# A change to a kernel

A Trainium2 kernel in Tile for eight cores. Each change is traced through the code before it is run; then its result is given, and at the end why.

## The inputs

From the reference program:

~~~python
kernel_name = 'mk_prb_d1_jaxref_r8_a50ee6'
~~~

The reference program's inputs, by name, type and shape, before any split over the cores:

~~~text
L0_attn_x: bfloat16 [4, 512, 128]
L0_attn_ln1_g: bfloat16 [128]
L0_attn_ln1_b: bfloat16 [128]
L0_attn_ln2_g: bfloat16 [128]
L0_attn_ln2_b: bfloat16 [128]
L0_attn_W_qkv: bfloat16 [128, 384]
L0_attn_W_O: bfloat16 [128, 128]
L0_attn_b_O: bfloat16 [128]
L0_attn_W_ug: bfloat16 [128, 256]
L0_attn_b_ug: bfloat16 [256]
L0_attn_B_w: bfloat16 [128, 128]
L0_attn_A: bfloat16 [128]
L0_attn_C_w: bfloat16 [128, 128]
L0_attn_mlp_W1: bfloat16 [128, 512]
L0_attn_mlp_b1: bfloat16 [512]
L0_attn_mlp_W2: bfloat16 [512, 128]
L0_attn_mlp_b2: bfloat16 [128]
L0_ffn_router_ln_w: bfloat16 [128]
L0_ffn_router_ln_b: bfloat16 [128]
L0_ffn_router_w: bfloat16 [128, 8]
L0_ffn_router_b: bfloat16 [8]
L0_ffn_exp_ln_w: bfloat16 [8, 128]
L0_ffn_exp_ln_b: bfloat16 [8, 128]
L0_ffn_w1: bfloat16 [8, 128, 512]
L0_ffn_b1: bfloat16 [8, 512]
L0_ffn_w2: bfloat16 [8, 512, 128]
L0_ffn_b2: bfloat16 [8, 128]
L0_ffn_out_ln_w: bfloat16 [128]
L0_ffn_out_ln_b: bfloat16 [128]
~~~

## The kernel

This version passes the check below. Lines that stand in the diff are not repeated here, as marked.

~~~python
import numpy as np
import ml_dtypes
import concourse.bass as bass
from concourse import mybir
A = mybir.ActivationFunctionType
ALU = mybir.AluOpType
AX = mybir.AxisListType
# ... lines 8 to 13 stand in the diff
    return {"L0_attn_x": (("core_a", "core_b"), None, None)}
def _tables():
    c = np.arange(128)
    ident = np.eye(128, dtype=np.float32)
    qsel = (c[:, None] % 32 == c[None, :] % 32).astype(np.float32)
# ... lines 19 to 26 stand in the diff
    m = np.where(band, 0.0, NEG).astype(np.float32)
    m0 = np.where(band & (kk >= 32), 0.0, NEG).astype(np.float32)
    dyn = np.zeros((2, 128, 514), np.float32)
    for h in range(2):
# ... lines 31 to 195 stand in the diff
            PE.matmul(Sg[g][:], qsel[gs, :], dyn[gs, 0:512], start=True, stop=False, tile_position=(32 * g, 0))
        for b in range(8):
# ... lines 198 to 368 stand in the diff
            DVE.bn_stats(st3[:, t, :], acc[:, t, :])
            DVE.bn_aggr(mv3[:, t, :], st3[:, t, :])
# ... lines 371 to 384 stand in the diff
        DVE.tensor_tensor(fin[:], f[:], s3[:], op=ALU.add)
        every = T([128, 8, 256], BF, "every")
        with tc.collective(replica_groups=[list(range(8))], shared_outs=[every[:]], sems=1) as cc:
# ... lines 388 to 394 stand in the diff
~~~

## The check

Each version is built for the chip and then run in the instruction-level simulator with its race detector on. The run must end, and the outputs must be finite and agree with the reference within bounds. A version can fail by a data race, a semaphore race, a deadlock, NaN or inf, wrong values, a read of memory that it has not written, or a refusal by the build. The simulator fills memory that was never written with NaN and refuses most reads of bytes that still belong to an earlier tile. Tile gives a tile its slot at its first write; tiles of one tag take their slots in the order in which the code first writes them, while other ready work may be reordered; a deadlock over slots is found when the kernel is built.

## Change 1, to the kernel above

~~~diff
--- before.py
+++ after.py
@@ -8,6 +8,7 @@
 BF = mybir.dt.bfloat16
 F32 = mybir.dt.float32
 U32 = mybir.dt.uint32
+ET = mybir.EngineType
 EPS = 1e-5
 NEG = -1.0e30
 def input_shard_spec():
@@ -19,8 +20,8 @@
     hmask = ((c[:, None] // 8) % 4 == np.arange(4)[None, :]).astype(np.float32)
     iota = np.tile(np.arange(8, dtype=np.float32)[None, :], (128, 1))
     j = np.arange(512)
-    sel = (c[:, None] % 32 == 2 * (j[None, :] // 128) + (j[None, :] % 128) // 64).astype(np.float32)
-    cst = np.concatenate([ident, qsel, hmask, iota, sel], axis=1)
+    sel = -(c[:, None] % 32 == 2 * (j[None, :] // 128) + (j[None, :] % 128) // 64).astype(np.float32)
+    cst = np.concatenate([qsel, hmask, iota, sel], axis=1)
     q = c[:, None] % 32
     kk = np.arange(64)[None, :]
     band = (kk > q) & (kk <= q + 32)
@@ -31,165 +32,160 @@
         for b in range(8):
             dyn[h, :, b * 64:(b + 1) * 64] = m0 if (h == 0 and b == 0) else m
         dyn[h, :, 512] = float(h)
-    return cst.astype(ml_dtypes.bfloat16), dyn.astype(ml_dtypes.bfloat16)
+    bf = ml_dtypes.bfloat16
+    return ident.astype(bf), cst.astype(bf), dyn.astype(bf)
 def kernel(tc, ins, outs):
     nc = tc.nc
     I = {k.replace("L0_", ""): v for k, v in ins.items()}
     out = outs[0]
-    cst_np, dyn_np = _tables()
+    id_np, cst_np, dyn_np = _tables()
+    id_d = nc.inline_tensor(id_np, name="id_tab")
     cst_d = nc.inline_tensor(cst_np, name="cst_tab")
     dyn_d = nc.inline_tensor(dyn_np, name="dyn_tab")
-    PE, ACT, DVE, POOL = nc.tensor, nc.scalar, nc.vector, nc.gpsimd
-    with tc.sbuf_pool(name="sb", bufs=1) as sb, tc.psum_pool(name="ps", bufs=1) as ps:
+    PE, ACT, DVE, POOL, SP = nc.tensor, nc.scalar, nc.vector, nc.gpsimd, nc.sync
+    with tc.sbuf_pool(name="sb", bufs=1) as sb, tc.psum_pool(name="ps", bufs=1) as ps, \
+            tc.manual_schedule(engines={ET.PE, ET.Activation, ET.DVE, ET.Pool, ET.SP}):
         def T(shape, dt, name):
             return sb.tile(shape, dt, name=name)
-        pid = nc.sync.partition_id()
+        def bank(tag, bufs, shape=(128, 512), dt=F32, name=None):
+            return ps.tile(list(shape), dt, tag=tag, bufs=bufs, name=name or tag)
+        def vrow(k):
+            return I[k].rearrange("(a d) -> a d", a=1)
+        pid = SP.partition_id()
         half = pid % 2
-        ACT.preload_act_table_set("natural_log_exp_and_others")
+        x0 = I["attn_x"][0]
         x_t = T([128, 4, 128], BF, "x_t")
-        x0 = I["attn_x"][0]
-        nc.sync.dma_start(out=x_t[:, 2:4, :], in_=x0[bass.ds(half * 256, 256), :].rearrange("(a p) d -> p a d", p=128))
-        nc.sync.dma_start(out=x_t[:, 0:2, :], in_=x0[0:256, :].rearrange("(a p) d -> p a d", p=128))
-        cst = T([128, 780], BF, "cst")
-        nc.scalar.dma_start(out=cst[:], in_=cst_d[:, :])
-        ident = cst[:, 0:128]
-        qsel = cst[:, 128:256]
-        sel = cst[:, 268:780]
-        rows = T([128, 128], BF, "rows")
-        POOL.memset(rows[:], 0.0)
-        R = {}
-        r = 0
-        def addrow(name, ap, n, eng, width=128):
-            nonlocal r
-            R[name] = r
-            eng.dma_start(out=rows[r:r + n, 0:width], in_=ap)
-            r += n
-        v1 = lambda k: I[k].rearrange("(a d) -> a d", a=1)
-        addrow("ln1_g", v1("attn_ln1_g"), 1, nc.scalar)
-        addrow("ln1_b", v1("attn_ln1_b"), 1, nc.scalar)
+        ident = T([128, 128], BF, "ident")
+        rows1 = T([2, 128], BF, "rows1")
+        cst = T([128, 652], BF, "cst")
+        ACT.dma_start(out=x_t[:, 0:2, :], in_=x0[0:256, :].rearrange("(p a) d -> p a d", a=2))
+        ACT.dma_start(out=ident[:], in_=id_d[:, :])
+        ACT.dma_start(out=rows1[0:1, :], in_=vrow("attn_ln1_g"))
+        ACT.dma_start(out=rows1[1:2, :], in_=vrow("attn_ln1_b"))
+        SP.dma_start(out=x_t[:, 2:4, :], in_=x0[bass.ds(half * 256, 256), :].rearrange("(p a) d -> p a d", a=2))
         wqkv = T([128, 384], BF, "wqkv")
-        nc.sync.dma_start(out=wqkv[:], in_=I["attn_W_qkv"][:, :])
+        SP.dma_start(out=wqkv[:], in_=I["attn_W_qkv"][:, :])
+        SP.dma_start(out=cst[:], in_=cst_d[:, :])
+        dyn = T([128, 514], BF, "dyn")
+        SP.dma_start(out=dyn[:], in_=dyn_d[bass.ds(half, 1), :, :].rearrange("a p f -> p (a f)"))
         wug = T([128, 256], BF, "wug")
-        nc.sync.dma_start(out=wug[:], in_=I["attn_W_ug"][:, :])
+        SP.dma_start(out=wug[:], in_=I["attn_W_ug"][:, :])
         bw = T([128, 128], BF, "bw")
-        nc.scalar.dma_start(out=bw[:], in_=I["attn_B_w"][:, :])
-        addrow("A", v1("attn_A"), 1, nc.gpsimd)
-        addrow("b_ug", I["attn_b_ug"].rearrange("(a d) -> a d", d=128), 2, nc.gpsimd)
-        addrow("rlw", v1("ffn_router_ln_w"), 1, nc.gpsimd)
-        addrow("rlb", v1("ffn_router_ln_b"), 1, nc.gpsimd)
-        addrow("ew", I["ffn_exp_ln_w"][:, :], 8, nc.gpsimd)
-        addrow("eb", I["ffn_exp_ln_b"][:, :], 8, nc.gpsimd)
-        addrow("b1", I["ffn_b1"].rearrange("e (c i) -> (e c) i", i=128), 32, nc.gpsimd)
-        addrow("rb", v1("ffn_router_b"), 1, nc.gpsimd, width=8)
-        dyn = T([128, 514], BF, "dyn")
-        nc.sync.dma_start(out=dyn[:], in_=dyn_d[bass.ds(half, 1), :, :].rearrange("a p f -> p (a f)"))
-        rw_b = T([128, 8], BF, "rw_b")
-        nc.scalar.dma_start(out=rw_b[:], in_=I["ffn_router_w"][:, :])
+        SP.dma_start(out=bw[:], in_=I["attn_B_w"][:, :])
         w1 = T([128, 8, 512], BF, "w1")
         w2 = T([128, 8, 4, 128], BF, "w2")
         w1v = I["ffn_w1"].rearrange("e h i -> h e i")
-        w2v = I["ffn_w2"].rearrange("e (c i) h -> i e c h", i=128)
-        nc.sync.dma_start(out=w1[:, 0:2, :], in_=w1v[:, 0:2, :])
-        nc.sync.dma_start(out=w2[:, 0:2], in_=w2v[:, 0:2])
+        w2v = I["ffn_w2"].rearrange("e (p c) h -> p e c h", c=4)
+        SP.dma_start(out=w1[:, 0:2, :], in_=w1v[:, 0:2, :])
+        rw_b = T([128, 8], BF, "rw_b")
+        SP.dma_start(out=rw_b[:], in_=I["ffn_router_w"][:, :])
+        SP.dma_start(out=w2[:, 0:2], in_=w2v[:, 0:2])
         wo = T([128, 128], BF, "wo")
-        nc.sync.dma_start(out=wo[:], in_=I["attn_W_O"][:, :])
+        SP.dma_start(out=wo[:], in_=I["attn_W_O"][:, :])
         cw = T([128, 128], BF, "cw")
-        nc.sync.dma_start(out=cw[:], in_=I["attn_C_w"][:, :])
-        addrow("ln2_g", v1("attn_ln2_g"), 1, nc.gpsimd)
-        addrow("ln2_b", v1("attn_ln2_b"), 1, nc.gpsimd)
-        addrow("b_O", v1("attn_b_O"), 1, nc.gpsimd)
-        addrow("mb2", v1("attn_mlp_b2"), 1, nc.gpsimd)
-        addrow("mb1", I["attn_mlp_b1"].rearrange("(c i) -> c i", i=128), 4, nc.gpsimd)
-        b2t = T([8, 128], BF, "b2t")
-        nc.gpsimd.dma_start(out=b2t[:], in_=I["ffn_b2"][:, :])
+        SP.dma_start(out=cw[:], in_=I["attn_C_w"][:, :])
         for e in range(2, 8, 2):
-            nc.sync.dma_start(out=w1[:, e:e + 2, :], in_=w1v[:, e:e + 2, :])
-            nc.sync.dma_start(out=w2[:, e:e + 2], in_=w2v[:, e:e + 2])
-        mw1 = T([128, 512], BF, "mw1")
-        nc.sync.dma_start(out=mw1[:], in_=I["attn_mlp_W1"][:, :])
-        mw2 = T([128, 4, 128], BF, "mw2")
-        nc.sync.dma_start(out=mw2[:], in_=I["attn_mlp_W2"].rearrange("(c i) h -> i c h", i=128))
+            SP.dma_start(out=w1[:, e:e + 2, :], in_=w1v[:, e:e + 2, :])
+            SP.dma_start(out=w2[:, e:e + 2], in_=w2v[:, e:e + 2])
+            if e == 2:
+                mw1 = T([128, 512], BF, "mw1")
+                SP.dma_start(out=mw1[:], in_=I["attn_mlp_W1"][:, :])
+                mw2 = T([128, 4, 128], BF, "mw2")
+                SP.dma_start(out=mw2[:], in_=I["attn_mlp_W2"].rearrange("(p c) h -> p c h", c=4))
         owb = T([128, 2, 128], BF, "owb")
-        nc.sync.dma_start(out=owb[:, 0, :], in_=v1("ffn_out_ln_w").to_broadcast([128, 128]))
-        nc.sync.dma_start(out=owb[:, 1, :], in_=v1("ffn_out_ln_b").to_broadcast([128, 128]))
-        NR = r
-        def bank(tag, bufs, shape=(128, 512), dt=F32, name=None):
-            return ps.tile(list(shape), dt, tag=tag, bufs=bufs, name=name or tag)
-        cf = T([128, 12], F32, "cf")
-        DVE.tensor_copy(cf[:], cst[:, 256:268])
-        hmask, iota = cf[:, 0:4], cf[:, 4:12]
+        SP.dma_start(out=owb[:, 0, :], in_=vrow("ffn_out_ln_w").to_broadcast([128, 128]))
+        SP.dma_start(out=owb[:, 1, :], in_=vrow("ffn_out_ln_b").to_broadcast([128, 128]))
+        rowsB = T([21, 128], BF, "rowsB")
+        rowsC = T([5, 128], BF, "rowsC")
+        RB = dict(rlw=0, rlb=1, A=2, b_ug=3, ew=5, eb=13)
+        RC = dict(ln2_g=0, ln2_b=1, b_O=2, mb2=3, rb=4)
+        POOL.dma_start(out=rowsB[0:1, :], in_=vrow("ffn_router_ln_w"))
+        POOL.dma_start(out=rowsB[1:2, :], in_=vrow("ffn_router_ln_b"))
+        POOL.dma_start(out=rowsB[5:13, :], in_=I["ffn_exp_ln_w"][:, :])
+        POOL.dma_start(out=rowsB[13:21, :], in_=I["ffn_exp_ln_b"][:, :])
+        POOL.dma_start(out=rowsB[2:3, :], in_=vrow("attn_A"))
+        POOL.dma_start(out=rowsB[3:5, :], in_=I["attn_b_ug"].rearrange("(a d) -> a d", d=128))
+        b1r = T([8, 512], BF, "b1r")
         epst = T([128, 4], F32, "epst")
         DVE.memset(epst[:, 0:1], EPS)
         DVE.memset(epst[:, 1:2], EPS * EPS)
         DVE.memset(epst[:, 2:4], -0.5)
+        DVE.memset(rowsC[:], 0.0)
+        ones = T([1, 256], BF, "ones")
+        DVE.memset(ones[:], 1.0)
+        mx = T([128, 4, 32], BF, "mx")
+        DVE.memset(mx[:], 0.0)
+        va = T([128, 4, 16, 9], BF, "va")
+        POOL.memset(va[:], 1.0)
         st = T([128, 4, 6], F32, "st")
         mv = T([128, 4, 2], F32, "mv")
         rA = T([128, 4], F32, "rA")
         r1 = T([128, 2], F32, "r1")
-        for h in (1, 0):
+        xhf = T([128, 2, 128], F32, "xhf")
+        xhb = T([128, 2, 128], BF, "xhb")
+        def stats(h):
             for t in (2 * h, 2 * h + 1):
                 DVE.bn_stats(st[:, t, :], x_t[:, t, :])
                 DVE.bn_aggr(mv[:, t, :], st[:, t, :])
             lnv = T([128, 2], F32, f"lnv{h}")
             ACT.activation(lnv[:], mv[:, 2 * h:2 * h + 2, 1], A.Ln, scale=1.0 + EPS, bias=epst[:, 1:2])
             ACT.activation(rA[:, 2 * h:2 * h + 2], lnv[:], A.Exp, scale=-0.5)
+        stats(0)
+        identf = T([128, 128], F32, "identf")
+        POOL.tensor_copy(identf[:], ident[:])
+        for t in (1, 0):
+            DVE.tensor_scalar(xhb[:, t, :], x_t[:, t, :], mv[:, t, 0:1], rA[:, t:t + 1], op0=ALU.subtract, op1=ALU.mult)
+        stats(1)
         lnv1 = T([128, 2], F32, "lnv1")
         ACT.activation(lnv1[:], mv[:, 2:4, 1], A.Ln, scale=1.0, bias=epst[:, 0:1])
         ACT.activation(r1[:], lnv1[:], A.Exp, scale=-0.5)
-        colp = bank("m", 2, (128, 128), BF, "colp")
-        PE.transpose(colp[:], rows[:], ident)
-        cols = T([128, 128], F32, "cols")
-        DVE.tensor_copy(cols[:], colp[:])
-        def col(name, j=0):
-            return cols[:, R[name] + j:R[name] + j + 1]
-        xhf = T([128, 2, 128], F32, "xhf")
-        xhb = T([128, 2, 128], BF, "xhb")
-        identf = T([128, 128], F32, "identf")
-        POOL.tensor_copy(identf[:], ident)
+        colp = bank("m", 2, (128, 2), BF, "colp")
+        PE.transpose(colp[:], rows1[:], ident[0:2, 0:2])
+        xTp = bank("a", 4, (128, 2, 128), BF, "xTp")
+        for t in (1, 0):
+            PE.transpose(xTp[:, t, :], xhb[:, t, :], ident[:])
+        xTo = bank("a", 4, (128, 2, 128), F32, "xTo")
         for t in range(2):
             DVE.tensor_scalar(xhf[:, t, :], x_t[:, 2 + t, :], mv[:, 2 + t, 0:1], rA[:, 2 + t:3 + t], op0=ALU.subtract, op1=ALU.mult)
-        for t in range(2):
-            DVE.tensor_scalar(xhb[:, t, :], x_t[:, t, :], mv[:, t, 0:1], rA[:, t:t + 1], op0=ALU.subtract, op1=ALU.mult)
-        xn = T([128, 2, 128], BF, "xn")
-        for t in range(2):
-            POOL.tensor_scalar(xn[:, t, :], x_t[:, 2 + t, :], mv[:, 2 + t, 0:1], r1[:, t:t + 1], op0=ALU.subtract, op1=ALU.mult)
-        xTo = bank("m", 2, (128, 256), F32, "xTo")
-        for t in range(2):
-            PE.transpose(xTo[:, t * 128:(t + 1) * 128], xhf[:, t, :], identf[:])
-        xTp = bank("m", 2, (128, 256), BF, "xTp")
-        for t in range(2):
-            PE.transpose(xTp[:, t * 128:(t + 1) * 128], xhb[:, t, :], ident)
+            PE.transpose(xTo[:, t, :], xhf[:, t, :], identf[:])
+        cols1 = T([128, 2], F32, "cols1")
+        DVE.tensor_copy(cols1[:], colp[:])
         xa = T([128, 512], BF, "xa")
-        DVE.tensor_scalar(xa[:, 256:512], xTo[:], col("ln1_g"), col("ln1_b"), op0=ALU.mult, op1=ALU.add)
-        DVE.tensor_scalar(xa[:, 0:256], xTp[:], col("ln1_g"), col("ln1_b"), op0=ALU.mult, op1=ALU.add)
-        xr = T([128, 256], F32, "xr")
-        DVE.tensor_scalar(xr[:], xTo[:], col("rlw"), col("rlb"), op0=ALU.mult, op1=ALU.add)
+        nat = lambda ap: ap.rearrange("p (q a) -> p a q", a=2)
+        DVE.tensor_scalar(nat(xa[:, 0:256]), xTp[:], cols1[:, 0:1], cols1[:, 1:2], op0=ALU.mult, op1=ALU.add)
+        DVE.tensor_scalar(nat(xa[:, 256:512]), xTo[:], cols1[:, 0:1], cols1[:, 1:2], op0=ALU.mult, op1=ALU.add)
         xhT = T([128, 256], BF, "xhT")
-        ACT.copy(xhT[:], xTo[:])
+        ACT.copy(xhT[:], xTo[:].rearrange("p a q -> p (a q)"))
         qp = bank("a", 4, (128, 256), F32, "qp")
         PE.matmul(qp[:], wqkv[:, 0:128], xa[:, 256:512], start=True, stop=True)
         kp = bank("a", 4, (128, 288), F32, "kp")
         PE.matmul(kp[:], wqkv[:, 128:256], xa[:, 224:512], start=True, stop=True)
-        vp = bank("a", 4, (128, 4, 128), F32, "vp")
+        colBp = bank("m", 2, (128, 21), BF, "colBp")
+        PE.transpose(colBp[:], rowsB[0:21, :], ident[0:21, 0:21])
+        cf = T([128, 12], F32, "cf")
+        POOL.tensor_copy(cf[:], cst[:, 128:140])
+        hmask, iota = cf[:, 0:4], cf[:, 4:12]
+        qsel = cst[:, 0:128]
+        sel = cst[:, 140:652]
+        qe = T([128, 8, 4, 32], BF, "qe")
+        qv = qp[:].rearrange("p (b q) -> p b q", q=32)
+        kT = T([128, 288], BF, "kT")
+        for h4 in (0, 1):
+            ACT.mul(qe[:, :, h4, :], qv, hmask[:, h4:h4 + 1])
+        for h4 in (2, 3):
+            DVE.tensor_scalar(qe[:, :, h4, :], qv, hmask[:, h4:h4 + 1], None, op0=ALU.mult)
+        DVE.tensor_copy(kT[:], kp[:])
+        vp = bank("m", 2, (128, 4, 128), F32, "vp")
         for b in range(8):
             c0 = (b % 2) * 64
             PE.matmul(vp[c0:c0 + 64, b // 2, :], xa[:, 224 + 32 * b:288 + 32 * b], wqkv[:, 256:384], start=True, stop=True, tile_position=(0, c0))
-        qe = T([128, 8, 4, 32], BF, "qe")
-        for h4 in range(4):
-            o = qe[:, :, h4, :]
-            i = qp[:].rearrange("p (b q) -> p b q", q=32)
-            if h4 % 2 == 0:
-                ACT.mul(o, i, hmask[:, h4:h4 + 1])
-            else:
-                DVE.tensor_scalar(o, i, hmask[:, h4:h4 + 1], None, op0=ALU.mult)
-        kT = T([128, 288], BF, "kT")
-        DVE.tensor_copy(kT[:], kp[:])
-        va = T([128, 4, 16, 9], BF, "va")
-        POOL.memset(va[:], 1.0)
-        for p in range(4):
-            ACT.copy(va[:, p, :, 0:8], vp[:, p, :].rearrange("p (h d) -> p h d", d=8))
-        mx = T([128, 4, 32], BF, "mx")
-        POOL.memset(mx[:], 0.0)
+        cols = T([128, 21], F32, "cols")
+        DVE.tensor_copy(cols[:], colBp[:])
+        def col(name, j=0):
+            return cols[:, RB[name] + j:RB[name] + j + 1]
+        xr = T([128, 256], F32, "xr")
+        DVE.tensor_scalar(xr[:], xTo[:].rearrange("p a q -> p (a q)"), col("rlw"), col("rlb"), op0=ALU.mult, op1=ALU.add)
+        ACT.copy(va[:, :, :, 0:8], vp[:].rearrange("p b (h d) -> p b h d", d=8))
         Sg = [bank("a", 4, (128, 512), F32, f"S{g}") for g in range(4)]
         for g in range(4):
             gs = slice(32 * g, 32 * g + 32)
@@ -198,171 +194,208 @@
             for g in range(4):
                 gs = slice(32 * g, 32 * g + 32)
                 PE.matmul(Sg[g][:, b * 64:(b + 1) * 64], qe[gs, b, :, :].rearrange("p h q -> p (h q)"), kT[gs, b * 32:b * 32 + 64], start=False, stop=(b == 7), tile_position=(32 * g, 0))
-        for g in range(4):
-            DVE.tensor_reduce(mx[:, g, 0:8], Sg[g][:].rearrange("p (b k) -> p b k", k=64), axis=AX.X, op=ALU.max)
-        mxp = bank("m", 2, (128, 128), BF, "mxp")
-        PE.transpose(mxp[:], mx[:].rearrange("p g c -> p (g c)"), ident)
-        nmx = T([128, 128], BF, "nmx")
-        DVE.tensor_scalar(nmx[:], mxp[:], -1.0, None, op0=ALU.mult)
+        POOL.dma_start(out=b1r[:], in_=I["ffn_b1"][:, :])
+        wdr = T([128, 128], BF, "wdr")
+        POOL.tensor_tensor(wdr[:], bw[:], wug[:, 0:128], op=ALU.add)
+        rwf = T([128, 8], F32, "rwf")
+        POOL.tensor_copy(rwf[:], rw_b[:])
+        flag = T([128, 1], F32, "flag")
+        POOL.tensor_copy(flag[:], dyn[:, 512:513])
+        POOL.dma_start(out=rowsC[4:5, 0:8], in_=vrow("ffn_router_b"))
+        xes, hes = {}, {}
+        def prep(e):
+            xe = sb.tile([128, 256], BF, tag="xe", bufs=3, name=f"xe{e}")
+            POOL.tensor_scalar(xe[:], xhT[:], col("ew", e), col("eb", e), op0=ALU.mult, op1=ALU.add)
+            hes[e] = sb.tile([128, 4, 256], BF, tag="he", bufs=8, name=f"he{e}")
+            xes[e] = xe
+        def up(e, j):
+            hp = bank("h", 2, (128, 2, 256), F32, "hp")
+            for c in range(2):
+                cc = 2 * j + c
+                PE.matmul(hp[:, c, :], b1r[0:8, cc::4], ident[0:8, e:e + 1].to_broadcast([8, 256]), start=True, stop=False)
+                PE.matmul(hp[:, c, :], w1[:, e, cc::4], xes[e][:], start=False, stop=True)
+            ACT.activation(hes[e][:, 2 * j:2 * j + 2, :], hp[:], A.Gelu)
+        prep(0)
+        prep(1)
+        ib = lambda n, r: ident[0:n, r:r + 1].to_broadcast([n, 128])
+        dp = bank("m", 2, (128, 512), F32, "dp")
+        PE.matmul(dp[:], wdr[:], xa[:], start=True, stop=False)
+        PE.matmul(dp[:], rowsB[0:21, :], ident[0:21, RB["b_ug"]:RB["b_ug"] + 1].to_broadcast([21, 512]), start=False, stop=True)
+        lp = bank("m", 2, (128, 2, 8), F32, "lp")
+        for t in range(2):
+            PE.matmul(lp[:, t, :], xr[:, t * 128:(t + 1) * 128], rwf[:], start=True, stop=False)
+            PE.matmul(lp[:, t, :], ib(5, RC["rb"]), rowsC[:, 0:8], start=False, stop=True)
+        up(0, 0)
+        up(0, 1)
         pT = T([128, 4, 4, 128], BF, "pT")
-        Tg = [bank("a", 4, (128, 4, 128), F32, f"ST{g}") for g in range(4)]
+        mxT = T([128, 128], BF, "mxT")
+        mxp = bank("h", 2, (128, 128), F32, "mxp")
+        Tg = []
         for g in range(4):
             gs = slice(32 * g, 32 * g + 32)
+            DVE.tensor_reduce(mx[:, g, 0:8], Sg[g][:].rearrange("p (b k) -> p b k", k=64), axis=AX.X, op=ALU.max)
+            PE.matmul(mxp[gs, :], mx[:, g, :], ident[:], start=True, stop=True, tile_position=(0, 32 * g))
+            Tg.append(bank("a", 4, (128, 4, 128), F32, f"ST{g}"))
             for p in range(4):
                 PE.matmul(Tg[g][:, p, :], dyn[gs, p * 128:(p + 1) * 128], qsel[gs, :], start=(p == 0), stop=False, tile_position=(32 * g, 0))
-        for b in range(8):
-            for g in range(4):
-                gs = slice(32 * g, 32 * g + 32)
+            for b in range(8):
                 c0 = (b % 2) * 64
                 PE.matmul(Tg[g][c0:c0 + 64, b // 2, :], kT[gs, b * 32:b * 32 + 64], qe[gs, b, :, :].rearrange("p h q -> p (h q)"), start=False, stop=False, tile_position=(32 * g, c0))
-        for p in range(4):
-            for g in range(4):
-                gs = slice(32 * g, 32 * g + 32)
-                PE.matmul(Tg[g][:, p, :], sel[gs, p * 128:(p + 1) * 128], nmx[gs, :], start=False, stop=(p == 3), tile_position=(32 * g, 0))
+            DVE.tensor_copy(mxT[gs, :], mxp[gs, :])
+            for p in range(4):
+                PE.matmul(Tg[g][:, p, :], sel[gs, p * 128:(p + 1) * 128], mxT[gs, :], start=False, stop=(p == 3), tile_position=(32 * g, 0))
+            ACT.activation(pT[:, g, :, :], Tg[g][:], A.Exp, scale=float(8 ** -0.5))
+        sT0 = T([128, 256], F32, "sT0")
+        s0 = T([128, 1], F32, "s0")
+        sT = T([128, 256], BF, "sT")
+        DVE.tensor_tensor_scan(sT0[:], col("A").to_broadcast([128, 256]), dp[:, 0:256], 0.0, op0=ALU.mult, op1=ALU.add)
+        DVE.tensor_scalar(s0[:], sT0[:, 255:256], flag[:], None, op0=ALU.mult)
+        DVE.tensor_tensor_scan(sT[:], col("A").to_broadcast([128, 256]), dp[:, 256:512], s0[:], op0=ALU.mult, op1=ALU.add)
+        ov = bank("a", 4, (128, 2, 16, 9), F32, "ov")
         for g in range(4):
-            ACT.activation(pT[:, g, :, :], Tg[g][:], A.Exp, scale=float(8 ** -0.5))
-        ov = bank("a", 4, (128, 2, 16, 9), F32, "ov")
-        for b in range(8):
-            rs = slice((b % 2) * 64, (b % 2) * 64 + 64)
-            cp = (b % 4) * 32
-            for h in range(16):
-                g, h4 = h // 4, h % 4
-                PE.matmul(ov[cp:cp + 32, b // 4, h, :], pT[rs, g, b // 2, h4 * 32:h4 * 32 + 32], va[rs, b // 2, h, :], start=True, stop=True, tile_position=((b % 2) * 64, cp))
+            for h4 in range(4):
+                for b in range(8):
+                    rs = slice((b % 2) * 64, (b % 2) * 64 + 64)
+                    cp = (b % 4) * 32
+                    h = 4 * g + h4
+                    PE.matmul(ov[cp:cp + 32, b // 4, h, :], pT[rs, g, b // 2, h4 * 32:h4 * 32 + 32], va[rs, b // 2, h, :], start=True, stop=True, tile_position=((b % 2) * 64, cp))
+        lg = T([128, 2, 8], F32, "lg")
+        DVE.tensor_copy(lg[:], lp[:])
+        m8 = T([128, 2, 8], F32, "m8")
+        i8 = T([128, 2, 8], U32, "i8")
+        for t in range(2):
+            DVE.max(m8[:, t, :], lg[:, t, :])
+            DVE.max_index(i8[:, t, :], m8[:, t, :], lg[:, t, :])
+        gp = bank("m", 2, (128, 2, 128), F32, "gp")
+        for t in range(2):
+            PE.matmul(gp[:, t, :], xa[:, 256 + t:512:2], wug[:, 128:256], start=True, stop=False)
+            PE.matmul(gp[:, t, :], ib(21, RB["b_ug"] + 1), rowsB[0:21, :], start=False, stop=True)
+        dm = T([128, 2], F32, "dm")
+        POOL.tensor_tensor(dm[:], m8[:, :, 0], m8[:, :, 1], op=ALU.subtract)
+        idf = T([128, 2, 2], F32, "idf")
+        POOL.tensor_copy(idf[:], i8[:, :, 0:2])
+        tg = T([128, 2], F32, "tg")
+        ACT.activation(tg[:], dm[:], A.Tanh, scale=0.5)
+        th = T([128, 2, 128], F32, "th")
+        ACT.activation(th[:], gp[:], A.Tanh, scale=0.5)
         rec = T([128, 2, 16], F32, "rec")
         DVE.reciprocal(rec[:], ov[:, :, :, 8])
         ob = T([128, 2, 128], BF, "ob")
+        oTp = bank("m", 2, (128, 256), BF, "oTp")
         for t in range(2):
             DVE.tensor_tensor(ob[:, t, :].rearrange("p (h d) -> p h d", d=8), ov[:, t, :, 0:8], rec[:, t, :].unsqueeze(2).to_broadcast([128, 16, 8]), op=ALU.mult)
-        oTp = bank("m", 2, (128, 256), BF, "oTp")
-        for t in range(2):
-            PE.transpose(oTp[:, t * 128:(t + 1) * 128], ob[:, t, :], ident)
+            PE.transpose(oTp[:, t * 128:(t + 1) * 128], ob[:, t, :], ident[:])
         oT = T([128, 256], BF, "oT")
         DVE.tensor_copy(oT[:], oTp[:])
-        wdr = T([128, 128], BF, "wdr")
-        POOL.tensor_tensor(wdr[:], bw[:], wug[:, 0:128], op=ALU.add)
-        dp = bank("m", 2, (128, 512), F32, "dp")
-        PE.matmul(dp[:], wdr[:], xa[:], start=True, stop=True)
-        dr = T([128, 512], F32, "dr")
-        flag = T([128, 1], F32, "flag")
-        POOL.tensor_copy(flag[:], dyn[:, 512:513])
-        DVE.tensor_scalar(dr[:, 0:256], dp[:, 0:256], col("b_ug"), flag[:], op0=ALU.add, op1=ALU.mult)
-        DVE.tensor_scalar(dr[:, 256:512], dp[:, 256:512], col("b_ug"), None, op0=ALU.add)
-        sT = T([128, 512], BF, "sT")
-        DVE.tensor_tensor_scan(sT[:], col("A").to_broadcast([128, 512]), dr[:], 0.0, op0=ALU.mult, op1=ALU.add)
-        gp = bank("m", 2, (128, 2, 128), F32, "gp")
-        ib = lambda name, j=0: ident[0:NR, R[name] + j:R[name] + j + 1].to_broadcast([NR, 128])
-        for t in range(2):
-            PE.matmul(gp[:, t, :], xa[:, 256 + t * 128:384 + t * 128], wug[:, 128:256], start=True, stop=False)
-            PE.matmul(gp[:, t, :], ib("b_ug", 1), rows[0:NR, :], start=False, stop=True)
-        ACT.preload_act_table_set("gelu_and_others")
-        th = T([128, 2, 128], F32, "th")
-        ACT.activation(th[:], gp[:], A.Tanh, scale=0.5)
+        xn = T([128, 2, 128], BF, "xn")
+        for t in range(2):
+            POOL.tensor_scalar(xn[:, t, :], x_t[:, 2 + t, :], mv[:, 2 + t, 0:1], r1[:, t:t + 1], op0=ALU.subtract, op1=ALU.mult)
+        POOL.dma_start(out=rowsC[0:1, :], in_=vrow("attn_ln2_g"))
+        POOL.dma_start(out=rowsC[1:2, :], in_=vrow("attn_ln2_b"))
+        POOL.dma_start(out=rowsC[2:3, :], in_=vrow("attn_b_O"))
+        POOL.dma_start(out=rowsC[3:4, :], in_=vrow("attn_mlp_b2"))
+        mb1r = T([1, 512], BF, "mb1r")
+        POOL.dma_start(out=mb1r[:], in_=vrow("attn_mlp_b1"))
+        b2t = T([8, 128], BF, "b2t")
+        POOL.dma_start(out=b2t[:], in_=I["ffn_b2"][:, :])
+        prep(2)
         woc = T([128, 2, 2, 128], BF, "woc")
         POOL.tensor_scalar(woc[:, 0, 0, :], wo[:], 0.5, None, op0=ALU.mult)
         POOL.tensor_scalar(woc[:, 0, 1, :], wo[:], 0.5, None, op0=ALU.mult)
         POOL.tensor_scalar(woc[:, 1, 0, :], cw[:], 0.5, None, op0=ALU.mult)
         POOL.tensor_scalar(woc[:, 1, 1, :], cw[:], -0.5, None, op0=ALU.mult)
-        halfid = T([128, 1], BF, "halfid")
-        POOL.tensor_scalar(halfid[:], ident[:, R["b_O"]:R["b_O"] + 1], 0.5, None, op0=ALU.mult)
-        pm = bank("a", 4, (128, 2, 2, 128), F32, "pm")
-        for t in range(2):
-            ts = slice(t * 128, (t + 1) * 128)
-            o2 = pm[:, t, :, :].rearrange("p a d -> p (a d)")
-            PE.matmul(o2, sT[:, 256 + t * 128:384 + t * 128], woc[:, 1].rearrange("p a d -> p (a d)"), start=True, stop=False)
-            PE.matmul(pm[:, t, :, :], halfid[0:NR, :].to_broadcast([NR, 128]), rows[0:NR, :].unsqueeze(1).to_broadcast([NR, 2, 128]), start=False, stop=False)
-            PE.matmul(pm[:, t, 0, :], ident, xn[:, t, :], start=False, stop=False)
-            PE.matmul(o2, oT[:, ts], woc[:, 0].rearrange("p a d -> p (a d)"), start=False, stop=True)
+        halfid = T([5, 1], BF, "halfid")
+        POOL.tensor_scalar(halfid[:], ident[0:5, RC["b_O"]:RC["b_O"] + 1], 0.5, None, op0=ALU.mult)
+        gw = T([128, 2, 2], F32, "gw")
+        POOL.tensor_scalar(gw[:, :, 0], tg[:], 0.5, 0.5, op0=ALU.mult, op1=ALU.add)
+        POOL.tensor_scalar(gw[:, :, 1], tg[:], -0.5, 0.5, op0=ALU.mult, op1=ALU.add)
+        prep(3)
+        pm = [bank("a", 4, (128, 2, 128), F32, f"pm{t}") for t in range(2)]
+        for t in range(2):
+            o2 = pm[t][:].rearrange("p a d -> p (a d)")
+            PE.matmul(o2, sT[:, t::2], woc[:, 1].rearrange("p a d -> p (a d)"), start=True, stop=False)
+            PE.matmul(pm[t][:], halfid[0:5, :].to_broadcast([5, 128]), rowsC[0:5, :].unsqueeze(1).to_broadcast([5, 2, 128]), start=False, stop=False)
+            PE.matmul(pm[t][:, 0, :], ident[:], xn[:, t, :], start=False, stop=False)
+        up(1, 0)
+        up(1, 1)
+        for t in range(2):
+            o2 = pm[t][:].rearrange("p a d -> p (a d)")
+            PE.matmul(o2, oT[:, t::2], woc[:, 0].rearrange("p a d -> p (a d)"), start=False, stop=True)
         x1 = T([128, 2, 128], F32, "x1")
-        for t in range(2):
-            DVE.tensor_tensor(x1[:, t, :], pm[:, t, 1, :], th[:, t, :], op=ALU.mult)
-            DVE.tensor_tensor(x1[:, t, :], pm[:, t, 0, :], x1[:, t, :], op=ALU.add)
         st2 = T([128, 2, 6], F32, "st2")
         mv2 = T([128, 2, 2], F32, "mv2")
         for t in range(2):
+            DVE.tensor_tensor(x1[:, t, :], pm[t][:, 1, :], th[:, t, :], op=ALU.mult)
+            DVE.tensor_tensor(x1[:, t, :], pm[t][:, 0, :], x1[:, t, :], op=ALU.add)
             DVE.bn_stats(st2[:, t, :], x1[:, t, :])
             DVE.bn_aggr(mv2[:, t, :], st2[:, t, :])
         rr2 = T([128, 2], F32, "rr2")
         POOL.tensor_scalar(rr2[:], mv2[:, :, 1], EPS, None, op0=ALU.add)
         POOL.tensor_tensor(rr2[:], rr2[:], epst[:, 2:4], op=ALU.pow)
-        hb = T([128, 2, 128], BF, "hb")
-        for t in range(2):
-            DVE.tensor_scalar(hb[:, t, :], x1[:, t, :], mv2[:, t, 0:1], rr2[:, t:t + 1], op0=ALU.subtract, op1=ALU.mult)
-        hTp = bank("m", 2, (128, 256), BF, "hTp")
-        for t in range(2):
-            PE.transpose(hTp[:, t * 128:(t + 1) * 128], hb[:, t, :], ident)
-        hT = T([128, 256], BF, "hT")
-        DVE.tensor_scalar(hT[:], hTp[:], col("ln2_g"), col("ln2_b"), op0=ALU.mult, op1=ALU.add)
-        mh = T([128, 4, 256], BF, "mh")
-        for j in range(2):
-            hp = bank("a", 4, (128, 2, 256), F32, "mhp")
-            PE.matmul(hp[:], rows[0:NR, :], ident[0:NR, R["mb1"] + 2 * j:R["mb1"] + 2 * j + 2].unsqueeze(2).to_broadcast([NR, 2, 256]), start=True, stop=False)
-            for c in range(2):
-                PE.matmul(hp[:, c, :], mw1[:, (2 * j + c) * 128:(2 * j + c + 1) * 128], hT[:], start=False, stop=(c == 1))
-            ACT.activation(mh[:, 2 * j:2 * j + 2, :], hp[:], A.Gelu)
-        mo = bank("a", 4, (128, 2, 128), F32, "mo")
-        for t in range(2):
-            for c in range(4):
-                PE.matmul(mo[:, t, :], mh[:, c, t * 128:(t + 1) * 128], mw2[:, c, :], start=(c == 0), stop=False)
-            PE.matmul(mo[:, t, :], ib("mb2"), rows[0:NR, :], start=False, stop=True)
-        xx1 = T([128, 2, 128], F32, "xx1")
-        POOL.tensor_tensor(xx1[:], x1[:], x_t[:, 2:4, :], op=ALU.add)
-        rwf = T([128, 8], F32, "rwf")
-        POOL.tensor_copy(rwf[:], rw_b[:])
-        lp = bank("m", 2, (128, 2, 8), F32, "lp")
-        for t in range(2):
-            PE.matmul(lp[:, t, :], xr[:, t * 128:(t + 1) * 128], rwf[:], start=True, stop=False)
-            PE.matmul(lp[:, t, :], ib("rb"), rows[0:NR, 0:8], start=False, stop=True)
-        lg = T([128, 2, 8], F32, "lg")
-        DVE.tensor_copy(lg[:], lp[:])
-        m8 = T([128, 2, 8], F32, "m8")
-        i8 = T([128, 2, 8], U32, "i8")
-        for t in range(2):
-            DVE.max(m8[:, t, :], lg[:, t, :])
-            DVE.max_index(i8[:, t, :], m8[:, t, :], lg[:, t, :])
-        idf = T([128, 2, 2], F32, "idf")
-        POOL.tensor_copy(idf[:], i8[:, :, 0:2])
-        dm = T([128, 2], F32, "dm")
-        POOL.tensor_tensor(dm[:], m8[:, :, 0], m8[:, :, 1], op=ALU.subtract)
-        tg = T([128, 2], F32, "tg")
-        ACT.activation(tg[:], dm[:], A.Tanh, scale=0.5)
-        gw = T([128, 2, 2], F32, "gw")
-        POOL.tensor_scalar(gw[:, :, 0], tg[:], 0.5, 0.5, op0=ALU.mult, op1=ALU.add)
-        POOL.tensor_scalar(gw[:, :, 1], tg[:], -0.5, 0.5, op0=ALU.mult, op1=ALU.add)
+        colCp = bank("m", 2, (128, 5), BF, "colCp")
+        PE.transpose(colCp[:, 0:4], rowsC[0:4, :], ident[0:4, 0:4])
+        colC = T([128, 5], F32, "colC")
+        DVE.tensor_copy(colC[:, 0:4], colCp[:, 0:4])
         oh = T([128, 2, 2, 8], F32, "oh")
         gate = T([128, 2, 8], F32, "gate")
         for t in range(2):
             for k in range(2):
                 DVE.tensor_scalar(oh[:, t, k, :], iota, idf[:, t, k:k + 1], gw[:, t, k:k + 1], op0=ALU.is_equal, op1=ALU.mult)
-        POOL.tensor_tensor(gate[:], oh[:, :, 0, :], oh[:, :, 1, :], op=ALU.add)
+        DVE.tensor_tensor(gate[:], oh[:, :, 0, :], oh[:, :, 1, :], op=ALU.add)
         gateb = T([128, 2, 8], BF, "gateb")
-        POOL.tensor_copy(gateb[:], gate[:])
+        DVE.tensor_copy(gateb[:], gate[:])
+        up(2, 0)
+        up(2, 1)
         gTp = bank("m", 2, (8, 256), BF, "gTp")
         for t in range(2):
-            PE.transpose(gTp[:, t * 128:(t + 1) * 128], gateb[:, t, :], ident)
+            PE.transpose(gTp[:, t * 128:(t + 1) * 128], gateb[:, t, :], ident[:])
+        hb = T([128, 2, 128], BF, "hb")
+        hTp = bank("m", 2, (128, 256), BF, "hTp")
+        for t in range(2):
+            DVE.tensor_scalar(hb[:, t, :], x1[:, t, :], mv2[:, t, 0:1], rr2[:, t:t + 1], op0=ALU.subtract, op1=ALU.mult)
+            PE.transpose(hTp[:, t * 128:(t + 1) * 128], hb[:, t, :], ident[:])
+        hT = T([128, 256], BF, "hT")
+        DVE.tensor_scalar(hT[:], hTp[:], colC[:, 0:1], colC[:, 1:2], op0=ALU.mult, op1=ALU.add)
         gT = T([8, 256], BF, "gT")
         DVE.tensor_copy(gT[:], gTp[:])
         acc = T([128, 2, 128], F32, "acc")
         bp = bank("m", 2, (128, 2, 128), F32, "bp")
         for t in range(2):
             PE.matmul(bp[:, t, :], gT[:, t * 128:(t + 1) * 128], b2t[:], start=True, stop=True)
-        ACT.copy(acc[:], bp[:])
-        for e in range(8):
-            xe = sb.tile([128, 256], BF, tag="xe", bufs=3, name=f"xe{e}")
-            POOL.tensor_scalar(xe[:], xhT[:], col("ew", e), col("eb", e), op0=ALU.mult, op1=ALU.add)
-            he = sb.tile([128, 4, 256], BF, tag="he", bufs=3, name=f"he{e}")
-            for j in range(2):
-                hp = bank("h", 2, (128, 2, 256), F32, "hp")
-                k = R["b1"] + 4 * e + 2 * j
-                PE.matmul(hp[:], rows[0:NR, :], ident[0:NR, k:k + 2].unsqueeze(2).to_broadcast([NR, 2, 256]), start=True, stop=False)
-                for c in range(2):
-                    PE.matmul(hp[:, c, :], w1[:, e, (2 * j + c) * 128:(2 * j + c + 1) * 128], xe[:], start=False, stop=(c == 1))
-                ACT.activation(he[:, 2 * j:2 * j + 2, :], hp[:], A.Gelu)
+        DVE.tensor_copy(acc[:], bp[:])
+        def down(e):
             eo = bank("m", 2, (128, 2, 128), F32, "eo")
             for t in range(2):
                 for c in range(4):
-                    PE.matmul(eo[:, t, :], he[:, c, t * 128:(t + 1) * 128], w2[:, e, c, :], start=(c == 0), stop=(c == 3))
+                    PE.matmul(eo[:, t, :], hes[e][:, c, t * 128:(t + 1) * 128], w2[:, e, c, :], start=(c == 0), stop=(c == 3))
             for t in range(2):
                 DVE.scalar_tensor_tensor(acc[:, t, :], eo[:, t, :], gate[:, t, e:e + 1], acc[:, t, :], op0=ALU.mult, op1=ALU.add)
+        for e in range(3, 8):
+            if e < 7:
+                prep(e + 1)
+            up(e, 0)
+            up(e, 1)
+            down(e - 3)
+        mh = T([128, 4, 256], BF, "mh")
+        for j in range(2):
+            hp = bank("h", 2, (128, 2, 256), F32, "mhp")
+            for c in range(2):
+                cc = 2 * j + c
+                PE.matmul(hp[:, c, :], mb1r[0:1, cc::4], ones[:], start=True, stop=False)
+                PE.matmul(hp[:, c, :], mw1[:, cc::4], hT[:], start=False, stop=True)
+            ACT.activation(mh[:, 2 * j:2 * j + 2, :], hp[:], A.Gelu)
+        for e in range(5, 8):
+            down(e)
+        xx1 = T([128, 2, 128], F32, "xx1")
+        obf = owb[:, 1, :].unsqueeze(1).to_broadcast([128, 2, 128])
+        owf = owb[:, 0, :].unsqueeze(1).to_broadcast([128, 2, 128])
+        POOL.tensor_tensor(xx1[:], x1[:], x_t[:, 2:4, :], op=ALU.add)
+        POOL.tensor_tensor(xx1[:], xx1[:], obf, op=ALU.add)
+        mo = bank("a", 4, (128, 2, 128), F32, "mo")
+        for t in range(2):
+            for c in range(4):
+                PE.matmul(mo[:, t, :], mh[:, c, t * 128:(t + 1) * 128], mw2[:, c, :], start=(c == 0), stop=False)
+            PE.matmul(mo[:, t, :], ib(5, RC["mb2"]), rowsC[:], start=False, stop=True)
         st3 = T([128, 2, 6], F32, "st3")
         mv3 = T([128, 2, 2], F32, "mv3")
         for t in range(2):
@@ -371,14 +404,10 @@
         rr3 = T([128, 2], F32, "rr3")
         POOL.tensor_scalar(rr3[:], mv3[:, :, 1], EPS, None, op0=ALU.add)
         POOL.tensor_tensor(rr3[:], rr3[:], epst[:, 2:4], op=ALU.pow)
+        s3 = T([128, 2, 128], F32, "s3")
+        DVE.tensor_tensor(s3[:], mo[:], xx1[:], op=ALU.add)
         f = T([128, 2, 128], F32, "f")
         fin = T([128, 2, 128], BF, "fin")
-        owf = owb[:, 0, :].unsqueeze(1).to_broadcast([128, 2, 128])
-        obf = owb[:, 1, :].unsqueeze(1).to_broadcast([128, 2, 128])
-        s2 = T([128, 2, 128], F32, "s2")
-        POOL.tensor_tensor(s2[:], xx1[:], obf, op=ALU.add)
-        s3 = T([128, 2, 128], F32, "s3")
-        DVE.tensor_tensor(s3[:], mo[:], s2[:], op=ALU.add)
         for t in range(2):
             DVE.tensor_scalar(f[:, t, :], acc[:, t, :], mv3[:, t, 0:1], rr3[:, t:t + 1], op0=ALU.subtract, op1=ALU.mult)
         DVE.tensor_tensor(f[:], f[:], owf, op=ALU.mult)
@@ -388,7 +417,6 @@
             (recv,) = cc.sems
             inc = cc.remote_dma_broadcast_einops(every[:], fin[:].rearrange("p a d -> p (a d)"), remote_sem=recv, repeat="R p f -> S p R f")
             cc.wait_inc(recv, inc, acquire=[every[:]])
-        ov_ = out.rearrange("b (h a p) d -> p (b h) a d", h=2, a=2)
-        ev = every[:].rearrange("p r (a d) -> p r a d", a=2)
-        nc.sync.dma_start(out=ov_[:, 0:4], in_=ev[:, 0:4])
-        nc.scalar.dma_start(out=ov_[:, 4:8], in_=ev[:, 4:8])
+        ov_ = out.rearrange("b (h p a) d -> p (b h) (a d)", h=2, a=2)
+        SP.dma_start(out=ov_[:, 0:4], in_=every[:, 0:4])
+        ACT.dma_start(out=ov_[:, 4:8], in_=every[:, 4:8])
~~~

### Trace

1. Hunks in order.
 - Tables: `ident` becomes its own tensor, `sel` is negated, and `cst` shrinks from 780 to 652 columns.
 - Pools: `tc.manual_schedule` over five engines is added.
 - Loads: tokens are laid out `(p a)`; `rows` splits into `rows1` [2], `rowsB` [21], `rowsC` [5], `b1r` [8,512] and `mb1r` [1,512]; `w2` and `mw2` use `(p c)`.
 - Front: `xTp`, `xTo`, `qp`, `kp` are in tag "a" (4), and `colp`, `colBp`, `vp` in "m" (2).
 - Attention: `mxp` is in "h" (2), and the loops run per `g`.
 - Scan: it is split in two with the carry `s0`.
 - MoE: `prep`/`up`/`down` are staggered, with `he` bufs=8.
 - Tail: `s2` folds into `xx1`, and the output view changes.

2. Constants: `qsel` 128 + `hmask` 4 + `iota` 8 + `sel` 512 = 652. The views `cst[:, 0:128]`, `cst[:, 128:140]` and `cst[:, 140:652]` match. In `-(...).astype(np.float32)` the method call binds before the minus, so the float array is negated, not a boolean one. This closes.

3. Is token order consistent? `x_t[p, a]` holds token 2p+a. `xTp[:, t, q]` is token 2q+t, and `nat(xa)` writes element (a, q) to column 2q+a, so `xa` is in natural order.
 - Attention and the scan use natural columns. `oT[:, t::2]`, `sT[:, t::2]` and `xa[:, 256 + t:512:2]` pick token 2q+t for row q of tile t, matching `xn[:, t, :]` and `x_t[:, 2+t]`.
 - `xhT` and `xr` keep (a q) order, so `lp[:, t]`, `gate[:, t]` and `eo[:, t]` also mean token 2q+t.
 - The output `"b (h p a) d -> p (b h) (a d)"` places h·256+2p+a. This closes.

4. Hidden order: `w1[:, e, cc::4]` yields hidden unit 4i+cc on partition i. `b1r[0:8, cc::4]` does the same, and `w2` viewed as `(p c)` holds row 4p+c. `mw1`/`mw2`/`mb1r` repeat this. All agree.

5. Bias selectors: RB has A=2, b_ug=3 and 4, ew 5..12, eb 13..20, which is 21 rows, all loaded by DMA. RC has 5 rows.
 - Could `rowsC` be read unwritten? `DVE.memset(rowsC[:], 0.0)` covers everything; row 4 receives only 8 columns and the rest stays 0.
 - `lp` reads all 5 rows before rows 0 to 3 are loaded, but they are zero and multiplied by zero. The later DMAs to rows 0 to 3 are traced after that read, and Tile tracks the WAR. No NaN arises.

6. Is the transpose `colBp` (128, 21) in bf16 harmful? The Trainium skill's PSUM page says a 2-byte transpose writes pairs as 4-byte words, and an odd count zeroes the half-word after the last element. Elements 0..20 start aligned at unit step, so each lands correctly. The zeroed half-word is bytes 42..43 of a bank the tile has to itself, because PSUM tiles are padded to a bank. `colCp` transposes 4 and `colp` 2. The values are sound; whether a builder check dislikes the odd count is not shown.

7. Row maxima: `PE.matmul(mxp[gs, :], mx[:, g, :], ident[:], ...)` gives the transpose of a [128,32] block in quadrant g, at position (0, 32g), K=128, M=32. The start flag clears only that quadrant.
 - The copy to `mxT[gs, :]` stays on the same partitions. `sel` row 2p+half picks block b, and the negative sign replaces the old `nmx`.
 - Each `mx` row includes the key kk=q+32, so the maxima are not the mask value. Columns 8..31 of each block come from the DVE memset.
 - `Tg[g]` opens with start only at p=0. The other columns find cleared bits and overwrite, and the bank receives one row tile only. This is correct.

8. `ov`: the loop is reordered to g, h4, b. Even b has row tile 0 and column 0 or 64; odd b has row tile 64 and column 32 or 96. Do different row tiles share a bank × quadrant? No: the quadrants differ. Every write has start=True and nothing accumulates.

9. Scan: the bias now enters `dp` through the second matmul. `sT0` ends at the state after 256 tokens, `s0` multiplies it by `flag`, and the second scan begins there. With flag 0 the state is 0; with flag 1 it equals the old continuous scan. `dp` is the only PSUM tensor input, and A is SBUF. `s0` is an fp32 [128,1] operand written just before on DVE, and Tile adds the wait.

10. Slots of "a" under fixed order: `xTp`, `xTo`, `qp`, `kp`, S0..S3, ST0..ST3, `ov`, `pm0`, `pm1`, `mo`.
 - S0 waits for `xa`. S3 waits for `xTo`, whose last reader is `xr` on DVE; `xr` needs `cols`, from `colBp`, which PE transposed before. S1 waits for `qe` and S2 for `kT`. None of these needs a PE instruction after S.
 - ST0 waits for the first `tensor_reduce`, which DVE does before waiting for `mxp`. `ov` waits for Exp of ST0. `pm0`, `pm1` and `mo` take ST1..ST3. No cycle.

11. Slots of "m": `colp`, `colBp`, `vp`, `dp`, `lp`, `gp`, `oTp`, `colCp`, `gTp`, `hTp`, `bp`, then `eo`.
 - `vp` waits for `cols1`, `dp` for `cols`, and `lp` for the ACT copy into `va`.
 - `gp` waits for both scans, which DVE issues before `reciprocal`. `oTp` waits for `lg`.
 - `colCp` waits for `th`, `gTp` for `oT`, and `hTp` for `colC`. `bp` waits for `gT`, which comes after `hT`; PE has by then issued the `hTp` transposes. No cycle.

12. Slots of "h": two `hp` of expert 0, `mxp`, two of expert 1, and on. `mxp` waits for the first Gelu, which ACT has before its Exps. `hp(1,1)` waits for the last `mxT` copy.
 - `xe` has bufs=3: `xe3` needs `up(0)`, `xe4` needs `up(1)`, ..., `xe7` needs `up(4)`, each earlier on PE.
 - `he` has eight slots for eight experts. At e=7 `down(4)` runs, then `mh`, then 5..7, so every expert is summed once.

13. Does POOL close a loop? POOL runs `prep(0)`, `prep(1)`, `dm` (after DVE `m8`), `idf`, `xn`, the DMAs, `prep(2)`, `woc`, `halfid`, `gw` (after ACT `tg`), `prep(3)`, then `rr2` after `mv2`. `m8` needs `lp` and the scans, not `pm`. `tg` precedes the Gelus of expert 1 on ACT. PE's `pm` needs `woc` and `halfid`, which wait for nothing later. DVE's `oh` needs `gw`, already issued. This holds.

14. Operands: POOL touches only SBUF (`xhT`, `cst`, `m8`, `i8`). The 4-D `va` copy has three free dimensions. `qp` is read by both ACT and DVE, a bank pair that Tile serializes. `hp[:, 1, :]` opens with a start after column group 0 is finished, so the cleared bits harm nothing. `he` grows by 10 KiB, in a total far below the limit.

15. Weighing: no certain fault was found. The riskiest new access is the 21-column transpose, closed by its aligned start and private bank. The riskiest order is S3 waiting for `xr`, closed by `colBp` being transposed before S. The remaining doubt is how `manual_schedule` goes with the collective and whether the builder accepts a pointer initial value in the scan; neither is shown. A pass is forecast.

Verdict before the run: it passes the check (chance of passing: 76 in 100).

### Result

The version passed the check.

## Why change 1 passed

A near version produced NaN or inf:

~~~text
concourse.bass_interp.WorkerFailure: Worker process crashed during simulation: 1 (exit code 1), 2 (exit code 1), 3 (exit code 1), 4 (exit code 1), 5 (exit code 1), 6 (exit code 1), 7 (exit code 1), 8 (exit code 1)
Worker 1 raised bass_rust.NonfiniteError: colBp_213 has 128 nan elements, 4.545454545454546%
(The other workers' errors are in this exception's `raised`, and on stderr.)
~~~

From that version to this one (the hunks that bear on the fault; 2 others are left out):

~~~diff
--- before.py
+++ after.py
@@ -96,5 +96,5 @@
         SP.dma_start(out=owb[:, 0, :], in_=vrow("ffn_out_ln_w").to_broadcast([128, 128]))
         SP.dma_start(out=owb[:, 1, :], in_=vrow("ffn_out_ln_b").to_broadcast([128, 128]))
-        rowsB = T([22, 128], BF, "rowsB")
+        rowsB = T([21, 128], BF, "rowsB")
         rowsC = T([5, 128], BF, "rowsC")
         RB = dict(rlw=0, rlb=1, A=2, b_ug=3, ew=5, eb=13)
@@ -161,6 +161,6 @@
         kp = bank("a", 4, (128, 288), F32, "kp")
         PE.matmul(kp[:], wqkv[:, 128:256], xa[:, 224:512], start=True, stop=True)
-        colBp = bank("m", 2, (128, 22), BF, "colBp")
-        PE.transpose(colBp[:], rowsB[0:22, :], ident[0:22, 0:22])
+        colBp = bank("m", 2, (128, 21), BF, "colBp")
+        PE.transpose(colBp[:], rowsB[0:21, :], ident[0:21, 0:21])
         cf = T([128, 12], F32, "cf")
         POOL.tensor_copy(cf[:], cst[:, 128:140])
@@ -180,5 +180,5 @@
             c0 = (b % 2) * 64
             PE.matmul(vp[c0:c0 + 64, b // 2, :], xa[:, 224 + 32 * b:288 + 32 * b], wqkv[:, 256:384], start=True, stop=True, tile_position=(0, c0))
-        cols = T([128, 22], F32, "cols")
+        cols = T([128, 21], F32, "cols")
         DVE.tensor_copy(cols[:], colBp[:])
         def col(name, j=0):
@@ -220,8 +220,6 @@
         ib = lambda n, r: ident[0:n, r:r + 1].to_broadcast([n, 128])
         dp = bank("m", 2, (128, 512), F32, "dp")
-        PE.matmul(dp[:], rowsB[0:22, :], ident[0:22, RB["b_ug"]:RB["b_ug"] + 1].to_broadcast([22, 512]), start=True, stop=False) if False else None
         PE.matmul(dp[:], wdr[:], xa[:], start=True, stop=False)
-        bug = T([22, 128], BF, "bug")
-        PE.matmul(dp[:], rowsB[0:22, :], ident[0:22, RB["b_ug"]:RB["b_ug"] + 1].to_broadcast([22, 512]), start=False, stop=True)
+        PE.matmul(dp[:], rowsB[0:21, :], ident[0:21, RB["b_ug"]:RB["b_ug"] + 1].to_broadcast([21, 512]), start=False, stop=True)
         lp = bank("m", 2, (128, 2, 8), F32, "lp")
         for t in range(2):
@@ -272,5 +270,5 @@
         for t in range(2):
             PE.matmul(gp[:, t, :], xa[:, 256 + t:512:2], wug[:, 128:256], start=True, stop=False)
-            PE.matmul(gp[:, t, :], ib(22, RB["b_ug"] + 1), rowsB[0:22, :], start=False, stop=True)
+            PE.matmul(gp[:, t, :], ib(21, RB["b_ug"] + 1), rowsB[0:21, :], start=False, stop=True)
         dm = T([128, 2], F32, "dm")
         POOL.tensor_tensor(dm[:], m8[:, :, 0], m8[:, :, 1], op=ALU.subtract)
~~~

The easiest break lies in `rowsB`. `PE.transpose(colBp[:], rowsB[0:21, :], ident[0:21, 0:21])` and the bias matmuls into `dp` and `gp` read every row, and no memset backs the tile, unlike `rowsC`. It holds because `rowsB = T([21, 128], BF, "rowsB")` equals what the POOL DMAs write: rows 0, 1, 2, 3 to 4, 5 to 12 and 13 to 20, which is 21.

The near version allocated and read 22 rows with the same loads, so row 21 was never written. The check fills memory that was never written with NaN. The transpose turned that row into one column of `colBp`: 128 of 128 × 22 = 2816 elements, or 4.545454%, exactly the message's count. The 22-row matmuls read the same row against a zero of `ident`, and a zero does not cancel NaN; this was not run, since the transpose came first.

The deciding rule comes from the code and the stated NaN fill: a tile that is transposed, and whose transpose is then read whole, must be written whole. The odd width of 21 costs only a zeroed half-word at bytes 42 to 43, which the Trainium skill's PSUM page describes and no line reads.

The trace in hindsight. The forecast was right. Step 5 decided it by counting 21 rows, "all loaded by DMA", against the 21 rows read; step 6 covered the odd transpose. The recount of 10 KiB for five more `he` tiles of 2 KiB agrees. The pass settles for the builder and simulator the doubts on the odd count, `manual_schedule` and the scan's pointer initial value; it settles nothing about a chip. Unchecked in the trace: the `pm` groups for t=0 and t=1 are open together across `up(1, 0)` and `up(1, 1)`. They are safe since `pm0` and `pm1` are separate tiles, hence separate banks, so one start cannot clear the other's bits.

To carry over. When parameter rows are packed into a tile that a transpose or selector matmul reads whole, and no memset backs it, add up the rows the loads write and compare them with the rows read: a zero in the selector does not cancel NaN.
